# A change to a kernel

A Trainium2 kernel in raw Bass. Each change is traced through the code before it is run; then its result is given, and at the end why.

## The inputs

From the reference program:

~~~python
kernel_name = 'mk_decoder_preln_d1_seqx_r4_0c82c5'
~~~

The reference program's inputs, by name, type and shape:

~~~text
x: float32 [16, 128, 256]
ctx_1024: float32 [16, 128, 256]
mask_1x1xSxS2_bk0: bool [1, 1, 128, 128]
L0_attn_W_Q: float32 [16, 64, 256]
L0_attn_b_Q: float32 [16, 64]
L0_attn_W_K: float32 [16, 64, 256]
L0_attn_b_K: float32 [16, 64]
L0_attn_W_V: float32 [16, 64, 256]
L0_attn_b_V: float32 [16, 64]
L0_attn_W_O: float32 [16, 256, 64]
L0_attn_b_O: float32 [256]
L0_xattn_Wq: float32 [256, 256]
L0_xattn_bq: float32 [256]
L0_xattn_Wk: float32 [256, 256]
L0_xattn_bk: float32 [256]
L0_xattn_Wv: float32 [256, 256]
L0_xattn_bv: float32 [256]
L0_xattn_Wo: float32 [256, 256]
L0_xattn_bo: float32 [256]
L0_ffn_gate_w: float32 [8, 256]
L0_ffn_gate_b: float32 [8]
L0_ffn_rms_w: float32 [8]
L0_ffn_w1: float32 [8, 256, 512]
L0_ffn_b1: float32 [8, 512]
L0_ffn_w2: float32 [8, 512, 256]
L0_ffn_b2: float32 [8, 256]
~~~

## The kernel

This version passes the check below. Parts that the changes do not touch are left out, as marked.

~~~python
# ... lines 1 to 6 stand in the diff
F32R = mybir.dt.float32r
U8 = mybir.dt.uint8
ALU = mybir.AluOpType
ACT = mybir.ActivationFunctionType
AX = mybir.AxisListType
P = 128
D = 256
KD = D // P
GROUPS = 4
TILES = 4
GT = TILES * P
QUADS = 16
PERIOD = QUADS
HEADS = 16
DH1, DH2 = 64, 16
CHUNKS1 = HEADS * DH1 // P
EXPERTS, HID = 8, 512
MCH = EXPERTS * HID // P
EARLY = 9
PIECE = 512
# ... lines 27 to 35 left out
def nth(count, ph, g, i):
    return count.credit + GROUPS * sum(count.per[:ph]) + g * count.per[ph] + i + 1
# ... lines 38 to 46 left out
QK = Count(0, (16, 4, 0))
QK_F1 = Count(1, (16, 4, 0))
KHALF = Count(0, (8, 0, 0))
VJ = Count(0, (16, 2, 0))
VJ_F1 = Count(1, (16, 2, 0))
OPROJ = Count(2, (8, 2, 0))
GRP = Count(0, (1, 1, 1))
GRP_F1 = Count(1, (1, 1, 1))
CTX = Count(0, (0, 1, 0))
MSTEP = Count(0, (0, 0, MCH))
MSTEP_F2 = Count(2, (0, 0, MCH))
MSTEP_F4 = Count(4, (0, 0, MCH))
def xte(ph, g, k):
    return (g if ph == 1 else g + GROUPS if ph == 2 else 0) * KD + k + 1
def xpe(ph, g, i):
# ... lines 62 to 69 stand in the diff
        def sb(name, shape, dt):
            return ctx.enter_context(nc.sbuf_tensor(name, shape, dt))
        def bank(name):
            return ctx.enter_context(nc.psum_tensor(name, [P, 512], F32))
        def sem(name):
            return ctx.enter_context(nc.semaphore(name))
        arena = sb("arena", [P, MCH * 2 * PIECE], F32R)
        work = (N1 + N2) * 2 * PIECE
        def piece(i, lo, k, a, b):
            at = i * 2 * PIECE + lo * PIECE + k * 256
            return arena[:, at + a:at + b]
        def region(cols):
            nonlocal work
            at = work
            work += cols
            return arena[:, at:at + cols]
        V = region(4096).rearrange("p (r t h s c) -> p r t h s c", r=2, t=TILES, h=4, s=2)
        K = region(4096).rearrange("p (r s b h c) -> p r s b h c", r=2, s=2, b=TILES, h=2)
        Q = region(2048).rearrange("p (r s c) -> p r s c", r=2, s=2)
        AT = region(2048).rearrange("p (r s c) -> p r s c", r=2, s=2)
        assert work == MCH * 2 * PIECE
        KEYS = (N1 + N2) * 2 * PIECE + 4096
        KP = arena[:, KEYS:KEYS + 2048].rearrange("p (r s c) -> p r s c", r=2, s=2)
        KS = arena[0:96, 4096:12288].rearrange("p (r u h t) -> p r u h t", r=2, u=4, h=2)
        QS = arena[0:96, 12288:16384].rearrange("p (r u t) -> p r u t", r=2, u=4)
# ... lines 95 to 100 left out
        probs = sb("probs", [P, 4, 512], F32)
# ... lines 102 to 131 left out
        stage = nc.dram_tensor("stage", (2, 2, 2, P, GT), F32, kind="Internal").ap()
        A0, A1, S0, S1, T, O, Y0, Y1 = (bank(n) for n in ("A0", "A1", "S0", "S1", "T", "O", "Y0", "Y1"))
        S, Y = (S0, S1), (Y0, Y1)
        H = (A0, A1, S0, S1)
# ... lines 136 to 174 left out
        qk_hi = sem("qk_hi")
        qk_lo = sem("qk_lo")
        v_ps = sem("v_ps")
        v_hi = sem("v_hi")
        v_lo = sem("v_lo")
# ... lines 180 to 197 left out
        h_hi = sem("h_hi")
        h_lo = sem("h_lo")
        f2_ps = sem("f2_ps")
        lg_ps = sem("lg_ps")
        lg_v = sem("lg_v")
        lg_a = sem("lg_a")
        lg_pow = sem("lg_pow")
        lg_exp = sem("lg_exp")
        fin = sem("fin")
        y_half = sem("y_half")
        x_gated = sem("x_gated")
        k_zero = sem("k_zero")
        k_staged = [sem("k_staged0"), sem("k_staged1")]
        q_staged = [sem("q_staged0"), sem("q_staged1")]
        kq_in = [sem("kq_in0"), sem("kq_in1")]
        kq_first = sem("kq_first")
        sp_gate = sem("sp_gate")
        ng_done = sem("ng_done")
        pe_gate = sem("pe_gate")
        dve_gate = sem("dve_gate")
        pool_gate = sem("pool_gate")
        LGV = 12
        XT_AT = 3
        SCORES = (7, 11)
        BOTH = (0, 1)
# ... lines 223 to 229 stand in the diff
              {12: [(0, (0,))], 13: [(0, (1,))], 14: [(1, (0,))], 15: [(1, (1,))]})
        XT1 = ((3, 4), (2, 3))
        ALL = tuple(range(TILES))
        STATS1 = ({0: ALL}, {-6: ALL[:2], -5: ALL[2:]})
        AGGR1 = (0, -4)
        NORM1 = ({1: ALL}, {-1: ALL[:2], 0: ALL[2:]})
        NORM_PARTED = {-3: ALL[:2], -2: ALL[2:]}
        PARTS_AT = -1
        BIAS_AT = (14, 17)
        RESIDUAL1 = (QUADS + 6, QUADS + 1)
        CROSS = ((0, 1), (0, 0), (1, 0), (1, 1))
        def opening(g):
            return isinstance(g, int) and g == 0
        def parted(ph, g):
            return ph == 0 and not opening(g) or ph == 1 and opening(g)
        def tokens_t(ph, g):
            if ph == 0:
                return XT if g % 2 else CT[0]
            return XA if ph == 1 and opening(g) else XT
        def steps(name, ph, g, v, lag=0):
            v -= lag
            ahead = ph == 2 or ph == 1 and g > 0
            if name == "exp":
                q = v - SCORES[ph]
                if ph == 1:
                    q -= not (opening(g) and q == 0)
                    if opening(g) and q == 0 and v > SCORES[ph]:
                        return []
                return [(q,)] if 0 <= q < QUADS else []
            if name == "quad":
                q = v - SCORES[ph]
                return [(q,)] if 0 <= q < QUADS else []
            if name in ("qk", "v"):
                if ph == 0:
                    j = v - XT_AT - 1
                    if opening(g) and v < 8:
                        jobs = (QK_OPEN if name == "qk" else V_OPEN).get(v, ())
                        return [(i, BOTH) for i in jobs]
                    return [(j, BOTH)] if 0 <= j < 16 else []
                jobs = (QK1 if name == "qk" else V1)[g > 0]
# ... lines 270 to 280 left out
            if name in ("residual", "bias"):
                at = QUADS - 1 if ph == 0 else RESIDUAL1[g == GROUPS - 1]
                if name == "residual":
                    if ph == 0 and g == GROUPS - 1:
                        half = v - SCORES[ph] - at
                        return [((half,),)] if half in BOTH else []
                    return [(BOTH,)] if v - SCORES[ph] == at else []
                if ph == 0:
                    return [(BIAS_AT.index(v + lag),)] if v + lag in BIAS_AT else []
                part = v - SCORES[ph] - at - ((2, 0)[g == GROUPS - 1] if ph == 1 else 1)
                return [(part,)] if 0 <= part < 2 else []
            if ph == 1 and opening(g) and name in ("xp", "xp_out", "stats", "norm", "aggr"):
                v -= SKIP
# ... lines 294 to 314 left out
            if name == "b2":
                return [()] if ph == 0 and opening(g) and v == 10 else []
            if name == "blank":
                return [()] if ph == 1 and opening(g) and v == SCORES[1] else []
            if name == "ctx":
                if ph == 1 and opening(g):
# ... lines 321 to 323 left out
        def run(order, does, ph, g, earlier, slots=PERIOD, later=()):
            skip = SKIP if ph == 1 and opening(g) else 0
            for n in range(skip, slots):
                kind = min(ph, 1)
                if ph == 0 and opening(g) and n < SCORES[0]:
                    kind = 2
                if ph == 0 and opening(g) and n == SCORES[0] + 1:
# ... lines 331 to 333 left out
                for name, what, lags in order[kind if kind < len(order) else 0]:
                    for p, gg, v in [(*e, n - skip + (i + 1) * PERIOD) for i, e in reversed([*enumerate(earlier)])] \
                            + [(ph, g, n)] + [(*e, n - PERIOD + (SKIP if e == (1, 0) else 0)) for e in later]:
# ... lines 337 to 349 left out
                    later=((1, g + 1) if g + 1 < GROUPS else (2, 0),))
            run(order, does, 2, 0, ((1, GROUPS - 1), (1, GROUPS - 2)), DRAIN)
        DRAIN = 20
        OPEN = 5
        MIXED = (7, 11)
        FIRST_EXPERTS = (4, 5, 6, 7, 12, 13)
        LEAD = len(FIRST_EXPERTS)
        UP_AHEAD = {11: (0,), 12: (1,), 13: (2,), 14: (3,), 16: (4,)}
        GELU_AHEAD = (0, 1)
        LOW_AHEAD = (0, 1)
        def raw_expert(m):
            return early[m % 3] if m < EARLY else wst[:, m % 4, :]
        def v2(job):
# ... lines 363 to 369 stand in the diff
            return WEIGHTS.index(i) + 1
        def w_piece(j):
            return WEIGHTS[j]
        def weight_ready(eng, j):
            i = WEIGHTS[j]
            if i in BY_DVE:
                eng.wait_ge(w_split, BY_DVE.index(i) + 1)
            else:
                eng.wait_ge(w_low, BY_POOL.index(i) + 1)
        def weight_slots(g, n):
            return {(0, 0): (1,), (0, 1): (0,), (0, 2): (2,), (0, 4): (5, 6), (0, 6): (4, 3),
                    (0, 9): (9,), (0, 10): (10,), (0, 11): (8,), (0, 12): (7,), (0, 13): (13,),
                    (0, 14): (14,), (1, 0): (12,), (1, 1): (11,), (1, 2): (15,), (1, 4): (16,), (1, 6): (17,), (1, 8): (18,),
# ... lines 383 to 387 left out
        def bank_qk(ph, g, job):
            if ph == 0:
                return {0: Y0, 1: S1, 3: Y1}.get(job, A0) if opening(g) else A0
            return bank1(g, job)
        def acc_v(g, job):
            if opening(g) and job == 1:
                return O[:, 0:D]
            return A1[:, D:2 * D] if opening(g) and job == 3 else A1[:, 0:D]
        PE_ORDER = (
            (("scores", "quad", (0, 0)), ("proj", "proj", (4, 6)),
             ("pv", "quad", (2, 5)), ("transpose", "quad", (1, 3)), ("xp", "xp", (0, 0)),
             ("v", "v", (0, 0)), ("qk", "qk", (0, 0))),
            (("pv", "quad", (2, 5)), ("scores", "quad", (0, 0)), ("proj", "proj", (4, 6)),
             ("xt1", "xt1", (0, 0)), ("v", "v", (0, 0)), ("qk", "qk", (0, 0)),
             ("xt0", "xt0", (0, 0)), ("transpose", "quad", (1, 3))),
            (("xt1", "xt1", (0, 0)), ("qk", "qk", (0, 0)), ("v", "v", (0, 0)), ("xt0", "xt0", (0, 0))),
            (("scores", "quad", (0, 0)), ("proj", "proj", (4, 6)), ("pv", "quad", (2, 5)),
             ("transpose", "quad", (1, 3)), ("v", "v", (0, 0)), ("qk", "qk", (0, 0))),
            (("scores", "quad", (0, 0)), ("proj", "proj", (4, 6)), ("v", "v", (0, 0)),
             ("pv", "quad", (2, 5)), ("transpose", "quad", (1, 3))))
        ACT_ORDER = (
            (("probs", "quad", (2, 4)), ("xp", "xp_out", (0, 0)), ("v", "v_out", (0, 0)),
             ("qk", "qk_out", (0, 0)), ("weight", "weight", (0, 0)), ("b2", "b2", (0, 0)),
             ("exp", "exp", (0, 0)), ("out", "quad", (2, 5))),
            (("probs", "quad", (2, 4)), ("out", "quad", (2, 5)), ("v", "v_out", (0, 0)),
             ("exp", "exp", (0, 0)), ("xt1", "xt1_out", (0, 0)), ("qk", "qk_out", (0, 0)),
             ("xt0", "xt0_out", (0, 0))),
            (("xt1", "xt1_out", (0, 0)), ("qk", "qk_out", (0, 0)), ("v", "v_out", (0, 0)),
             ("xt0", "xt0_out", (0, 0)), ("weight", "weight", (0, 0))),
            (("probs", "quad", (2, 4)), ("v", "v_out", (0, 0)), ("exp", "exp", (0, 0)),
             ("out", "quad", (2, 5)), ("qk", "qk_out", (0, 0))),
            (("probs", "quad", (2, 4)), ("v", "v_out", (0, 0)), ("exp", "exp", (0, 0)),
             ("out", "quad", (2, 5))))
        DVE_ORDER = (
            (("inverse", "quad", (1, 2)), ("out", "quad", (3, 5)), ("probs", "quad", (2, 4)),
# ... lines 423 to 429 stand in the diff
            (("xt1", "xt1_out", (0, 0)), ("qk", "qk_out", (0, 0)), ("v", "v_out", (0, 0)),
             ("stats", "stats", (0, 0)), ("aggr", "aggr", (0, 0)), ("norm", "norm", (0, 0)),
             ("xt0", "xt0_out", (0, 0))),
            (("inverse", "quad", (1, 2)), ("out", "quad", (3, 5)), ("probs", "quad", (2, 4)),
             ("max", "quad", (0, 0)), ("v", "v_out", (0, 0)), ("qk", "qk_out", (0, 0)),
             ("residual", "residual", (4, 6)), ("stats", "stats", (0, 0)), ("aggr", "aggr", (0, 0)),
             ("norm", "norm", (0, 0))),
            (("inverse", "quad", (1, 2)), ("max", "quad", (0, 0)), ("out", "quad", (3, 5)),
             ("probs", "quad", (2, 4)), ("v", "v_out", (0, 0)), ("stats", "stats", (0, 0))),
            (("inverse", "quad", (1, 2)), ("v", "v_out", (0, 0)), ("qk", "k_out", (0, 0)),
             ("max", "quad", (0, 0)), ("qk", "q_out", (0, 0))))
        POOL_ORDER = (
            (("normalise", "quad", (1, 2)), ("out_hi", "quad", (3, 5)), ("out_low", "quad", (3, 6)),
             ("bias", "bias", (4, 6)), ("aggr", "aggr", (0, 0)),
             ("ctx", "ctx", (0, 0))),
            (("normalise", "quad", (1, 2)), ("out_hi", "quad", (3, 5)), ("out_low", "quad", (3, 6)),
# ... lines 446 to 448 left out
            (("normalise", "quad", (1, 2)), ("out_hi", "quad", (3, 5)), ("out_low", "quad", (3, 6)),
             ("bias", "bias", (4, 6)), ("aggr", "aggr", (0, 0)),
             ("ctx", "ctx", (0, 0))),
            (("normalise", "quad", (1, 2)), ("blank", "blank", (0, 0)), ("out_hi", "quad", (3, 5)),
             ("out_low", "quad", (3, 6)), ("ctx", "ctx", (0, 0))))
        block = ctx.enter_context(nc.Block())
        @block.sync
        def _(sp):
            def tokens(g):
                sp.dma_start(xs[:, TILES * g:TILES * (g + 1), :], x[g]).then_inc(x_in, 16)
            def context(g):
                sp.dma_start(craw[:, :].rearrange("p (k t) -> p k t", k=KD),
                             ctxT[g]).then_inc(c_in, 16)
            for t in range(2):
                sp.dma_start(xs[:, t:t + 1, :], x[0][:, t:t + 1, :]).then_inc(x_tile[t], 16)
            for i in range(4):
                sp.dma_start(wst[:, i, :], pieces[w_piece(i)]).then_inc(w_in[i], 16)
            for j in range(4, N1 + N2):
                weight_ready(sp, j - 4)
                sp.dma_start(wst[:, j % 4, :], pieces[w_piece(j)]).then_inc(w_in[j % 4], 16)
# ... lines 469 to 472 left out
            def experts(g):
                for j in range(4):
                    m = 4 * g + j
                    if isinstance(g, int) and m == EARLY:
                        sp.wait_ge(pv_ps, nth(SLOT_F2, 1, GROUPS - 1, QUADS - 1))
                    if not isinstance(g, int) or m >= EARLY:
                        sp.wait_ge(e_split, m - 3)
                    elif m >= 3:
                        sp.wait_ge(e_split, m - 2)
                    sp.dma_start(raw_expert(m) if isinstance(g, int) else wst[:, j, :],
                                 pieces[N1 + N2 + m]).then_inc(w_in[j], 16)
            def stack_free(g, r):
                if opening(g):
                    if r:
                        sp.wait_ge(oproj, nth(OPROJ, 0, GROUPS - 1, CHUNKS1 - 1))
                    else:
                        sp.wait_ge(k_zero, 2)
                        sp.wait_ge(qk_ps, nth(QK, 0, GROUPS - 1, 15))
                else:
                    sp.wait_ge(scores_ps, nth(SLOT, 1, g, 8 * r + 7 - QUADS))
# ... lines 493 to 509 stand in the diff
                    stack_free(g, r)
# ... lines 511 to 519 stand in the diff
                sp.wait_ge(q_staged[r], STAGED * (g + 1))
                for i, s in enumerate((0, 0, 1)):
# ... lines 522 to 534 stand in the diff
                    for u in range(PAIRS_FIRST):
                        sp.dma_start(QS[32 * i:32 * i + 32, 0, u, :].bitcast(F32),
                                     Q[32 * u:32 * u + 32, 0, s, :].bitcast(F32)).then_inc(kq_first, 16)
            for g in range(GROUPS):
                if g + 1 < GROUPS:
# ... lines 540 to 551 stand in the diff
                    stack_keys(0, 1)
                    stack_queries(0, 1)
                else:
                    for r, is_key in CROSS:
                        (stage_keys if is_key else stage_queries)(g, r)
                        (stack_keys if is_key else stack_queries)(g, r)
            sp.wait_ge(c_lo, nth(CTX, 1, GROUPS - 1, 0))
            for g in range(4):
                experts(g)
            with sp.Fori(4, MCH // 4) as g:
                experts(g)
            for g in range(GROUPS):
                for j in range(2):
                    sp.wait_ge(fin, 2 * g + j + 1)
                    sp.dma_start(out[g][:, 2 * j:2 * j + 2, :], yo[:, 2 * j:2 * j + 2, :]).then_inc(out_dma, 16)
            sp.wait_ge(out_dma, GROUPS * 32)
        @block.tensor
        def _(pe):
            def three(acc, lhs, rhs, first=True, last=True, shared=False):
                for i, (a, b) in enumerate(((0, 0), (0, 1), (1, 0))):
                    mm = pe.matmul(acc, lhs[a], rhs[b], start=first and i == 0,
                                   stop=last and i == 2, skip_group_check=shared)
                return mm
            def tokens_done(ph, g, k):
                if parted(ph, g):
                    pe.wait_ge(xp_lo, xpe(ph, g, 3))
                else:
# ... lines 579 to 590 stand in the diff
                    pe.wait_ge(qk_lo, nth(QK_F1, 1, g, i - 2))
            def project_qk(ph, g, job, halves):
                if ph == 0:
                    c, is_k = job // 2, (job + 1) % 2
                    i, col, src, bank = 4 * (c // 2) + is_k, (c % 2) * P, tokens_t(ph, g), bank_qk(ph, g, job)
                    if not (opening(g) and job < 4):
                        pe.wait_ge(qk_lo, nth(QK_F1, ph, g, job - 2 if opening(g) and job == 4 else job - 1))
                    if job == 0:
                        if opening(g):
                            keep_busy(5)
                        else:
                            tokens_done(ph, g, KD - 1)
                else:
                    c, is_k = CROSS[job]
                    i, col, src, bank = N1 + is_k, c * P, CT[g % 2] if is_k else tokens_t(1, g), bank1(g, job)
                    if 0 in halves:
                        bank_free(g, job)
                    if is_k:
# ... lines 609 to 612 left out
                for k in halves:
                    if ph == 0 and opening(g) and job == 0:
# ... lines 615 to 619 left out
            def project_v(ph, g, job, halves):
                if ph == 0:
                    if opening(g) and job == 2:
                        pe.wait_ge(v_lo, nth(VJ_F1, ph, g, 0))
                    elif not (opening(g) and job < 4):
                        pe.wait_ge(v_lo, nth(VJ_F1, ph, g, job - 1))
# ... lines 626 to 637 left out
                weight_ready(pe, w_order(i) - 1)
                for t, acc in tiles:
                    for k in range(KD):
                        mm = three(acc,
                                   [src[:, s, k, t * P:(t + 1) * P] for s in (0, 1)],
                                   [piece(i, s, k, 0, D) for s in (0, 1)],
                                   k == 0, k == KD - 1)
                if 1 in halves:
                    mm.then_inc(v_ps, 1)
            def scores(ph, g, n):
                c = n // 2
                if ph == 0 and n % 2 == 0:
                    pe.wait_ge(qk_lo, nth(QK_F1, ph, g, 2 * c + 1))
# ... lines 651 to 657 stand in the diff
                if ph == 1:
                    pe.sem_inc(pe_gate, 1)
                    pe.matmul(S[n % 2][:, :].rearrange("p (u c) -> p u c", u=4), identr[:, :],
                              dropped[:, :].unsqueeze(1).to_broadcast([P, 4, P]),
                              start=True, stop=True, skip_group_check=True)
                for j in range(2):
                    b = 2 * (n % 2) + j if ph == 0 else n % 4
                    acc, at = S[n % 2][:, 256 * j:256 * (j + 1)], slice(b * P, (b + 1) * P)
                    if ph == 0:
                        r = c % 2
                        mm = three(acc, [Q[:, r, s, at] for s in (0, 1)],
                                   [K[:, r, s, b, :, :].rearrange("p h c -> p (h c)") for s in (0, 1)])
                    else:
                        r, u = n // 8, n % 8 // 4 * 2 + j
                        mm = pe.matmul(acc.rearrange("p (h c) -> p h c", h=2), QS[:, r, u, at],
                                       KS[:, r, u, :, at], start=False, stop=True, skip_group_check=True)
                mm.then_inc(scores_ps, 1)
            def transpose_probs(ph, g, n):
                pe.wait_ge(normed, nth(SLOT, ph, g, n))
                pe.wait_ge(pt_lo, nth(SLOT_F1, ph, g, n - 1))
                for u in range(4):
                    mm = pe.transpose(T[:, u * P:(u + 1) * P], probs[:, n % 4, u * P:(u + 1) * P],
                                      ident[:, :])
                mm.then_inc(pt_ps, 1)
            def probs_v(ph, g, n):
# ... lines 683 to 686 left out
                if ph == 0:
                    cp = c // 2
                    if n % 4 < 2:
                        pe.wait_ge(v_lo, nth(VJ_F1, ph, g, 4 * cp + 2 * (n % 2) + 1))
# ... lines 691 to 699 left out
                else:
                    if n in (0, 2):
                        pe.wait_ge(v_lo, nth(VJ_F1, ph, g, n // 2))
                    r, i, b = n // 8, n % 8 // 4, n % 4
                    for u in range(4):
                        mm = pe.matmul(O[32 * u:32 * u + 32, b * P:(b + 1) * P],
                                       V2[:, b, 4 * r + u, 32 * i:32 * i + 32],
                                       probs[:, n % 4, u * P:(u + 1) * P],
                                       start=i == b == 0, stop=i == 1, skip_group_check=True)
                mm.then_inc(pv_ps, 1)
            def project_out(ph, g, c, tiles):
# ... lines 711 to 717 left out
                if c == 0:
                    if ph == 0 and opening(g):
# ... lines 720 to 729 left out
            def transpose_tokens(ph, g, banks, free, halves=range(KD)):
                by_tile = ph == 0 and opening(g)
                if not by_tile:
                    pe.wait_ge(ln_x, nth(GRP, ph, g, 0))
                for k in halves:
                    if free[k]:
                        pe.wait_ge(*free[k])
# ... lines 737 to 742 left out
                        mm = pe.transpose(banks[k][:, t * P:(t + 1) * P], xn[:, t, k * P:(k + 1) * P],
                                          ident[:, :])
                    mm.then_inc(xt_ps, 1)
            def transpose_part(ph, g, i):
                pe.wait_ge(ln_x, nth(GRP, ph, g, 0))
                pe.wait_ge(v_lo, nth(VJ_F1, 0, g - 1 if ph == 0 else GROUPS - 1, 10 + i))
                pe.wait_ge(xp_lo, xpe(ph, g, i - 1))
                for j in range(2):
                    t, k = i // 2 * 2 + j, i % 2
                    mm = pe.transpose(A1[:, D + j * P:D + (j + 1) * P], xn[:, t, k * P:(k + 1) * P],
                                      ident[:, :])
                mm.then_inc(xp_ps, 1)
            def transpose_group(ph, g, k):
# ... lines 756 to 762 stand in the diff
            def keep_busy(count):
                for _ in range(count):
                    pe.matmul(S0[:, :].rearrange("p (u c) -> p u c", u=4), ones[:, :],
                              ones[:, :].unsqueeze(1).to_broadcast([P, 4, P]), start=True, stop=True)
            def sum_b2(ph, g, n):
                if ph == 0 and opening(g) and n == 8:
                    pe.wait_ge(b2_split, 2)
                    for i in range(2):
                        mm = pe.matmul(Y0[:, 0:D], ones[0:EXPERTS, :], b2half[:, i, :], start=i == 0, stop=i == 1)
                    mm.then_inc(b2_ps, 1)
            pe.wait_ge(warm, 1)
            keep_busy(20)
            pe.wait_ge(ready, 2)
# ... lines 776 to 844 left out
        def _(act):
# ... lines 846 to 850 left out
            at = 2 * D + 2 * EXPERTS
            act.dma_start(b2raw[:, :], rows[0:1, at:at + EXPERTS * D].rearrange("o (e d) -> (o e) d", e=EXPERTS)
# ... lines 853 to 859 left out
            def part_hi(ph, g, i):
                cols, k = slice(i // 2 * D, i // 2 * D + D), i % 2
                act.wait_ge(xp_ps, xpe(ph, g, i))
                act.wait_ge(v_ps, nth(VJ, 0, g - 1 if ph == 0 else GROUPS - 1, 11 + i))
                if ph == 0 and g >= 2:
                    act.wait_ge(qk_ps, nth(QK, 0, g - 2, 15))
                    act.wait_ge(v_ps, nth(VJ, 0, g - 2, 15))
                if ph == 1:
                    act.wait_ge(qk_ps, nth(QK, 0, GROUPS - 1, 11))
                act.activation(tokens_t(ph, g)[:, 0, k, cols], A1[:, D:2 * D], ACT.Copy).then_inc(xp_hi, 1)
            def weight_hi(i):
                j = w_order(i) - 1
                act.wait_ge(w_in[j % 4], 16 * (j // 4 + 1))
                scale = (DH1 ** -0.5 if i < N1 and i % 4 == 0 else DH2 ** -0.5 if i == N1 else 1.0)
                act.activation(arena[:, i * 2 * PIECE:i * 2 * PIECE + PIECE], wst[:, j % 4, :], ACT.Copy,
                               scale=scale).then_inc(w_hi, 1)
            def qk_evac(ph, g, job):
                if ph == 0:
                    c, is_k, bank = job // 2, (job + 1) % 2, bank_qk(ph, g, job)
                else:
                    (c, is_k), bank = CROSS[job], bank1(g, job)
                if ph == 0 and job == 0 and opening(g):
                    act.wait_ge(ready_b, 2)
                    act.wait_ge(ready, 3)
                if ph == 1 and g > 0:
                    act.wait_ge((k_staged if is_k else q_staged)[c], STAGED * g)
                if ph == 1 and g == 0 and job == 2:
                    act.wait_ge(scores_ps, nth(SLOT, 0, GROUPS - 1, QUADS - 1))
                act.wait_ge(qk_ps, nth(QK, ph, g, job))
                if not is_k:
                    col = (BQ1 if ph == 0 else BQ2) + c
                    last = act.activation(Q[:, c % 2, 0, :], bank[:, :], ACT.Identity,
                                          bias=bias[:, col:col + 1])
                elif ph == 0:
                    for h in range(2):
                        rows_ = slice(h * DH1, (h + 1) * DH1)
                        last = act.activation(K[rows_, c % 2, 0, :, h, :],
                                              bank[rows_, :].rearrange("p (b c) -> p b c", b=TILES),
                                              ACT.Identity, bias=bias[rows_, BK1 + c:BK1 + c + 1])
                        if h == 0:
                            last.then_inc(k_half, 1)
                else:
                    last = act.activation(KP[:, c, 0, :], bank[:, :], ACT.Identity,
                                          bias=bias[:, BK2 + c:BK2 + c + 1])
                last.then_inc(qk_hi, 1)
            def v_evac(ph, g, job):
                act.wait_ge(v_ps, nth(VJ, ph, g, 3 if ph == 0 and opening(g) and job == 2 else job))
                if ph == 0:
                    cp, t = job // 4, job % 4
                    if t == 0 and (cp > 1 or not opening(g)):
# ... lines 910 to 912 left out
                else:
# ... lines 914 to 917 left out
                    act.activation(v2(job), v2_raw(g, job), ACT.Copy).then_inc(v_lo, 1)
            def xt_evac(ph, g, k):
                tokens_hi(ph, g, (A1, A0), (k,))
            def exp_probs(ph, g, n):
# ... lines 922 to 926 left out
                for u in range(4):
                    last = act.activation(probs[:, n % 4, u * P:(u + 1) * P],
# ... lines 929 to 931 left out
            def probs_hi(ph, g, n):
# ... lines 933 to 938 left out
                else:
                    act.activation(probs[:, n % 4, :], T[:, :], ACT.Copy).then_inc(pt_lo, 1)
# ... lines 941 to 947 left out
            def expert_hi(m):
                at = m * 2 * PIECE
                act.wait_ge(w_in[m % 4], 16 * ((N1 + N2 + m) // 4 + 1))
                act.activation(arena[:, at:at + PIECE], raw_expert(m), ACT.Copy).then_inc(e_hi, 1)
            def hidden(g, m):
# ... lines 953 to 956 left out
                act.activation(probs[:, m % 4, :], H[m % 4][:, :], ACT.Gelu,
                               bias=bias[:, B1 + m:B1 + m + 1]).then_inc(act_done, 1)
            def weights(ph, g, n):
# ... lines 960 to 967 left out
                if ph == 0:
                    if opening(g) and n == 15:
                        act.activation(gate[:, :, 0, :], gst[:, :].rearrange("p (k e) -> p k e", k=KD),
                                       ACT.Copy).then_inc(g_hi, 1)
            attentions(act, ACT_ORDER, {
                "exp": exp_probs, "probs": probs_hi, "out": out_first, "qk": qk_evac, "v": v_evac,
# ... lines 974 to 976 left out
            def experts(g):
                last = isinstance(g, int) and g == GROUPS - 1
                for m in range(MCH):
# ... lines 980 to 983 left out
                    act.activation(PT[:, m % 2, 0, :], probs[:, m % 4, :], ACT.Copy).then_inc(h_hi, 1)
# ... lines 985 to 996 left out
        def _(dve):
# ... lines 998 to 1012 left out
            def ln_apply(ph, g, tiles):
# ... lines 1014 to 1016 left out
                elif not (ph == 0 and g == 0):
                    dve.wait_ge(xt_ps, xte(0, 0, KD - 1) if ph == 0 else xte(ph, g, -1))
                for t in tiles:
# ... lines 1020 to 1024 left out
                    if ph == 0 and opening(g) and t < TILES - 1:
# ... lines 1026 to 1028 left out
            def tokens_lo(ph, g, banks, halves=range(KD)):
                for k in halves:
                    dve.wait_ge(xt_hi, xte(ph, g, k))
                    to = tokens_t(ph, g)
                    last = dve.tensor_tensor(to[:, 1, k, :], banks[k][:, :], to[:, 0, k, :].bitcast(F32),
                                             ALU.subtract)
                    last.then_inc(xt_lo, 1)
            def part_lo(ph, g, i):
                cols, k, to = slice(i // 2 * D, i // 2 * D + D), i % 2, tokens_t(ph, g)
                dve.wait_ge(xp_hi, xpe(ph, g, i))
                sub_lo(to[:, 1, k, cols], A1[:, D:2 * D], to[:, 0, k, cols], xp_lo)
            def weight_lo(i):
                dve.wait_ge(w_hi, w_order(i))
                scale = (DH1 ** -0.5 if i < N1 and i % 4 == 0 else DH2 ** -0.5 if i == N1 else 1.0)
                at = i * 2 * PIECE
                dve.scalar_tensor_tensor(arena[:, at + PIECE:at + 2 * PIECE],
                                         wst[:, (w_order(i) - 1) % 4, :], scale,
                                         arena[:, at:at + PIECE].bitcast(F32), ALU.mult,
                                         ALU.subtract).then_inc(w_split, 1)
            def qk_low(ph, g, job):
                if ph == 0:
                    c, is_k, bank = job // 2, (job + 1) % 2, bank_qk(ph, g, job)
                else:
                    (c, is_k), bank = CROSS[job], bank1(g, job)
                if ph == 0 and is_k:
                    dve.wait_ge(k_half, nth(KHALF, ph, g, c))
                else:
                    dve.wait_ge(qk_hi, nth(QK, ph, g, job))
                if not is_k:
                    col = (BQ1 if ph == 0 else BQ2) + c
                    last = dve.scalar_tensor_tensor(Q[:, c % 2, 1, :], bank[:, :], bias[:, col:col + 1],
                                                    Q[:, c % 2, 0, :].bitcast(F32), ALU.add, ALU.subtract)
                elif ph == 0:
                    for h in range(2):
                        rows_ = slice(h * DH1, (h + 1) * DH1)
                        if h == 1:
                            dve.wait_ge(qk_hi, nth(QK, ph, g, job))
# ... lines 1066 to 1070 left out
                else:
                    last = dve.scalar_tensor_tensor(KP[:, c, 1, :], bank[:, :], bias[:, BK2 + c:BK2 + c + 1],
                                                    KP[:, c, 0, :].bitcast(F32), ALU.add, ALU.subtract)
                last.then_inc(qk_lo, 1)
            def v_low(ph, g, job):
                if ph == 0:
                    dve.wait_ge(v_hi, nth(VJ, ph, g, 3 if opening(g) and job == 2 else job))
                    r, t = job // 4 % 2, job % 4
                    sub_lo(V[:, r, t, :, 1, :], acc_v(g, job).rearrange("p (h c) -> p h c", h=4),
                           V[:, r, t, :, 0, :], v_lo)
# ... lines 1081 to 1094 left out
            def probs_low(ph, g, n):
# ... lines 1096 to 1098 left out
                elif n % 2 == 0:
                    dve.wait_ge(pt_ps, nth(SLOT_F4, ph, g, n))
                    dve.tensor_copy(probs[:, n % 4, :], T[:, :]).then_inc(pt_lo, 1)
            def out_sum(ph, g, n):
# ... lines 1103 to 1114 left out
                elif n % 8 == 7:
# ... lines 1116 to 1120 left out
            def add_residual(ph, g, halves):
# ... lines 1122 to 1124 left out
                for j in halves:
                    at = g * TILES + 2 * j
                    dst = xs[:, bass.ds(at, 2), :] if not isinstance(at, int) else xs[:, at:at + 2, :]
# ... lines 1128 to 1131 left out
            def stats(ph, g, tiles):
                first = ph == 0 and opening(g)
                if ph == 0 and not first:
                    dve.wait_ge(x_in, (GROUPS - 1) * 16)
                elif ph > 0:
# ... lines 1137 to 1145 left out
            def xt_low(ph, g, k):
                tokens_lo(ph, g, (A1, A0), (k,))
            def hidden_lo(g, m):
                dve.wait_ge(h_hi, nth(MSTEP, 2, g, m))
                sub_lo(PT[:, m % 2, 1, :], probs[:, m % 4, :], PT[:, m % 2, 0, :], h_lo)
            def expert_lo(m):
                at = m * 2 * PIECE
                dve.wait_ge(e_hi, m + 1)
                sub_lo(arena[:, at + PIECE:at + 2 * PIECE], raw_expert(m), arena[:, at:at + PIECE],
                       e_split)
            def weights(ph, g, n):
# ... lines 1157 to 1164 left out
                if ph == 0 and opening(g):
# ... lines 1166 to 1171 left out
            attentions(dve, DVE_ORDER, {
                "max": row_max, "inverse": row_inverse, "probs": probs_low, "out": out_sum,
# ... lines 1174 to 1176 left out
            def gating(g, step):
# ... lines 1178 to 1192 left out
                elif step == 1:
                    after(1)
                    dve.tensor_tensor(lg[:, 1, :], lg[:, 0, :], lg[:, 0, :], ALU.mult).then_inc(lg_v, 1)
                elif step == 2:
                    after(2)
                    dve.tensor_reduce(gs[:, 0, :], l3(1), axis=AX.X, op=ALU.add).then_inc(lg_v, 1)
                elif step == 3:
# ... lines 1200 to 1202 left out
                elif step == 4:
                    dve.wait_ge(lg_pow, g + 1)
                    dve.tensor_tensor(l3(1), l3(0), col(2), ALU.mult).then_inc(lg_v, 1)
                elif step == 5:
                    after(5)
                    dve.tensor_tensor(l3(2), l3(1), row(1), ALU.mult).then_inc(lg_v, 1)
                elif step == 6:
                    after(6)
                    dve.tensor_reduce(gs[:, 3, :], l3(2), axis=AX.X, op=ALU.max).then_inc(lg_v, 1)
                elif step == 7:
                    after(7)
                    dve.tensor_tensor(l3(3), l3(2), col(3), ALU.subtract).then_inc(lg_v, 1)
                elif step == 8:
                    dve.wait_ge(lg_exp, g + 1)
                    dve.tensor_reduce(gs[:, 4, :], l3(4), axis=AX.X, op=ALU.add).then_inc(lg_v, 1)
                elif step == 9:
                    after(9)
                    dve.reciprocal(gs[:, 5, :], gs[:, 4, :]).then_inc(lg_v, 1)
                elif step == 10:
                    after(10)
                    dve.tensor_scalar(gs[:, 6, :], gs[:, 5, :], 1e-6, None, ALU.add).then_inc(lg_v, 1)
                elif step == 11:
                    after(11)
                    dve.reciprocal(gs[:, 3, :], gs[:, 6, :]).then_inc(lg_v, 1)
                elif step == 12:
                    after(12)
                    dve.tensor_tensor(gs[:, 7, :], gs[:, 5, :], gs[:, 3, :], ALU.mult).then_inc(ng_done, 1)
            def tokens(g, t):
                at = g * TILES + t
                return xs[:, at, :] if isinstance(at, int) else \
                    xs[:, bass.ds(at, 1), :].rearrange("p a d -> p (a d)")
# ... lines 1234 to 1288 left out
        def _(pool):
            for s, c in ((pt_ps, 4), (exped, 2), (pv_ps, 2), (pt_lo, 1), (o_sum, 1), (o_lo, 2), (oproj, 2),
                         (qk_lo, 1), (v_lo, 1), (y_read, 1), (act_done, 4), (h_lo, 4), (f2_ps, 2)):
# ... lines 1292 to 1304 left out
            def weight_low(i):
                raw = wst[:, (w_order(i) - 1) % 4, :]
                at = i * 2 * PIECE
                pool.wait_ge(w_hi, w_order(i))
                pool.tensor_tensor(arena[:, at + PIECE:at + 2 * PIECE], raw,
                                   arena[:, at:at + PIECE].bitcast(F32), ALU.subtract).then_inc(w_low, 1)
# ... lines 1311 to 1315 left out
            def normalise(ph, g, n):
                pool.wait_ge(inverted, nth(SLOT, ph, g, n))
                p3 = probs[:, n % 4, :].rearrange("p (u c) -> p u c", u=4)
# ... lines 1319 to 1324 left out
            def out_hi(ph, g, n):
                if ph == 0 or n % 8 == 7:
                    i, to, raw = out_split(ph, g, n)
# ... lines 1328 to 1331 left out
                    pool.tensor_copy(to[:, 0, :], raw).then_inc(o_hi, 1)
            def out_low(ph, g, n):
                if ph == 0 or n % 8 == 7:
                    i, to, raw = out_split(ph, g, n)
                    pool.wait_ge(o_hi, nth(SPLIT, ph, g, i))
                    pool.tensor_tensor(to[:, 1, :], raw, to[:, 0, :].bitcast(F32),
                                       ALU.subtract).then_inc(o_lo, 1)
            def out_bias(ph, g, part):
# ... lines 1340 to 1345 left out
                at = g * TILES + 2 * part
                dst = xs[:, at:at + 2, :] if isinstance(at, int) else xs[:, bass.ds(at, 2), :]
# ... lines 1348 to 1351 left out
            def split_context(ph, g, to, part):
                k = part % 2
                raw, hi, lo = (craw[:, k * GT:(k + 1) * GT], CT[to % 2][:, 0, k, :],
                               CT[to % 2][:, 1, k, :])
                if part == 0:
                    pool.wait_ge(c_in, nth(CTX, 1, to, 0) * 16)
                    if to == 0:
                        pool.wait_ge(qk_ps, nth(QK, 0, GROUPS - 2, 15))
                        pool.wait_ge(v_ps, nth(VJ, 0, GROUPS - 2, 15))
                    if to == 1:
                        pool.wait_ge(scores_ps, nth(SLOT, 0, GROUPS - 1, QUADS - 1))
                    if to > 1:
                        pool.wait_ge(qk_ps, nth(QK, 1, to - 2, 3))
                        pool.wait_ge(v_ps, nth(VJ, 1, to - 2, 1))
# ... lines 1366 to 1370 left out
                if part == 2:
                    pool.wait_ge(c_hi, nth(CTX, 1, to, 0))
                rest = pool.tensor_tensor(lo, raw, hi.bitcast(F32), ALU.subtract)
                if part == 3:
                    rest.then_inc(c_lo, 1)
            def blank_keys(half):
                if half == 0:
                    pool.wait_ge(oproj, nth(OPROJ, 0, GROUPS - 1, 5))
                    pool.wait_ge(qk_ps, nth(QK, 1, 0, 2))
                at = 8192 + 2048 * half
                pool.memset(arena[:, at:at + 2048].bitcast(F32), 0.0).then_inc(k_zero, 1)
            def once(ph, g, n):
                if (ph, g, n) == (0, 2, 2):
                    pool.wait_ge(w_low, len(BY_POOL))
                    pool.wait_ge(w_split, len(BY_DVE))
# ... lines 1386 to 1394 stand in the diff
                        split_context(0, g, 0, n - 5)
                    for i in weight_slots(g, n - 1):
                        if i in BY_POOL:
                            if i == 5:
                                pool.wait_ge(qk_lo, nth(QK_F1, 0, 0, 0))
                            weight_low(i)
                if (ph, n) == (0, 3) and opening(g):
                    split_b2()
                if (ph, n) == (0, 1) and opening(g):
                    pool.wait_ge(b_in, 64)
                    for at, w, dh in ((BQ1, 8, DH1), (BQ2, 2, DH2)):
                        pool.tensor_scalar(bias[:, at:at + w], bias[:, at:at + w], dh ** -0.5, None,
                                           ALU.mult).then_inc(ready_b, 1)
# ... lines 1408 to 1420 left out
def kernel(**inputs):
    import numpy as np
    import concourse.bacc as bacc
    from concourse.bass_utils import run_bass_kernel_spmd as run
# ... lines 1425 to 1431 left out
    by_pair = np.arange(D).reshape(2, 2, 2, 2, DH2).transpose(0, 3, 1, 2, 4).reshape(D)
# ... lines 1433 to 1461 left out
~~~

## The check

Each version is built for the chip and then run in the instruction-level simulator with its race detector on. The run must end, and the outputs must be finite and agree with the reference within bounds. A version can fail by a data race, a semaphore race, a deadlock, NaN or inf, wrong values, a read of memory that it has not written, or a refusal by the build. The simulator fills memory that was never written with NaN and refuses most reads of bytes that still belong to an earlier tile.

## Change 1, to the kernel above

~~~diff
--- before.py
+++ after.py
@@ -1,6 +1,5 @@
 from collections import namedtuple
 from contextlib import ExitStack
-import itertools
 import concourse.bass as bass
 from concourse import mybir
 F32 = mybir.dt.float32
@@ -62,8 +61,11 @@
     return (g - 1 if ph == 0 else GROUPS - 1) * 4 + i + 1
 LNST = Count(0, (TILES, TILES, TILES))
 KQ_IN = 9 * 16
-KQ_FIRST = 18 * 16
+KEYS_IN = 6 * 16
+KQ_FIRST = KEYS_IN + 6 * 16
 PAIRS_FIRST = 2
+def kq(r, g):
+    return KQ_IN * g - (KEYS_IN if r == 0 and g > 0 else 0)
 STAGED = 2 * 16
 def build(nc, x, ctxT, mask, pieces, gateT, biases, rows, out):
     with ExitStack() as ctx:
@@ -223,7 +225,7 @@
         SKIP = 4
         QK_OPEN = {4: (0, 1), 7: (2, 3)}
         V_OPEN = {4: (0,), 5: (1,), 7: (2, 3)}
-        QK1 = ({SKIP + 4: [(0, BOTH), (1, BOTH)], SKIP + 5: [(2, BOTH), (3, BOTH)]},
+        QK1 = ({SKIP + 1: [(0, BOTH)], SKIP + 4: [(1, BOTH)], SKIP + 5: [(2, BOTH), (3, BOTH)]},
                {0: [(0, (0,))], 1: [(0, (1,))], 4: [(1, (0,))], 5: [(1, (1,))],
                 6: [(2, (0,))], 7: [(2, (1,))], 8: [(3, (0,))], 11: [(3, (1,))]})
         V1 = ({SKIP + 6: [(0, BOTH)], SKIP + 7: [(1, BOTH)]},
@@ -363,7 +365,7 @@
             return V2[:, 2 * job:2 * job + 2, :, :].rearrange(
                 "p t u (h c) -> p (t u) h c", h=4)[:, :, 0:4:3, :]
         def bank1(g, i):
-            return (A0, A1)[(i + (g == 0)) % 2]
+            return (A0, A1)[i % 2]
         def v2_raw(g, job):
             return bank1(g, 4 + job)[:, :].rearrange("p (u h c) -> p u h c", h=2, c=DH2)
         def w_order(i):
@@ -423,7 +425,7 @@
              ("max", "quad", (0, 0)), ("residual", "residual", (4, 6)),
              ("v", "v_out", (0, 0)), ("xp", "xp_out", (0, 0)), ("qk", "qk_out", (0, 0)), ("stats", "stats", (0, 0)),
              ("aggr", "aggr", (0, 0)), ("norm", "norm", (0, 0))),
-            (("inverse", "quad", (1, 2)), ("probs", "quad", (2, 4)), ("out", "quad", (3, 5)),
+            (("probs", "quad", (2, 4)), ("inverse", "quad", (1, 2)), ("out", "quad", (3, 5)),
              ("v", "v_out", (0, 0)), ("max", "quad", (0, 0)), ("xt1", "xt1_out", (0, 0)),
              ("qk", "qk_out", (0, 0)), ("xt0", "xt0_out", (0, 0)), ("stats", "stats", (0, 0)),
              ("aggr", "aggr", (0, 0)), ("norm", "norm", (0, 0)), ("residual", "residual", (4, 6))),
@@ -493,17 +495,16 @@
             def stage_keys(g, r):
                 sp.wait_ge(qk_lo, nth(QK_F1, 1, g, CROSS.index((r, 1))))
                 if g > 0:
-                    sp.wait_ge(kq_in[r], KQ_IN * g)
+                    sp.wait_ge(kq_in[r], kq(r, g))
                 for s in range(2):
                     sp.dma_start(stage[r, 0, s], KP[:, r, s, :].bitcast(F32)).then_inc(k_staged[r], 16)
             def stage_queries(g, r):
                 sp.wait_ge(qk_lo, nth(QK_F1, 1, g, CROSS.index((r, 0))))
                 if g > 0:
-                    sp.wait_ge(kq_in[r], KQ_IN * g)
+                    sp.wait_ge(kq_in[r], kq(r, g))
                 for s in range(2):
                     sp.dma_start(stage[r, 1, s], Q[:, r, s, :].bitcast(F32)).then_inc(q_staged[r], 16)
             def stack_keys(g, r):
-                us = slice(PAIRS_FIRST if g == r == 0 else 0, 4)
                 if g == 0 and r == 1:
                     sp.wait_ge(k_zero, 4)
                 else:
@@ -511,9 +512,9 @@
                 sp.wait_ge(k_staged[r], STAGED * (g + 1))
                 for i, s in enumerate((0, 1, 0)):
                     for h in range(2):
-                        sp.dma_start(KS[32 * i + 16 * h:32 * i + 16 * h + 16, r, us, h, :].bitcast(F32),
-                                     stage[r, 0, s].rearrange("(u h d) t -> h d u t", h=2, d=DH2)[h][:, us, :]
-                                     ).then_inc(kq_in[r], 16)
+                        sp.dma_start(KS[32 * i + 16 * h:32 * i + 16 * h + 16, r, :, h, :].bitcast(F32),
+                                     stage[r, 0, s].rearrange("(u h d) t -> h d u t", h=2, d=DH2)[h]
+                                     ).then_inc(kq_first if g == r == 0 else kq_in[r], 16)
             def stack_queries(g, r):
                 us = slice(PAIRS_FIRST if g == r == 0 else 0, 4)
                 stack_free(g, r)
@@ -522,13 +523,6 @@
                     sp.dma_start(QS[32 * i:32 * i + 32, r, us, :].bitcast(F32),
                                  stage[r, 1, s].rearrange("(u d) t -> d u t", d=32)[:, us, :]
                                  ).then_inc(kq_in[r], 16)
-            def first_keys():
-                for i, s in ((0, 0), (2, 0), (1, 1)):
-                    sp.wait_ge((qk_hi, qk_lo)[s], nth((QK, QK_F1)[s], 1, 0, 0))
-                    for u, h in itertools.product(range(PAIRS_FIRST), range(2)):
-                        at, to = 32 * u + 16 * h, 32 * i + 16 * h
-                        sp.dma_start(KS[to:to + 16, 0, u, h, :].bitcast(F32),
-                                     KP[at:at + 16, 0, s, :].bitcast(F32)).then_inc(kq_first, 16)
             def first_queries():
                 for i, s in ((0, 0), (1, 0), (2, 1)):
                     sp.wait_ge((qk_hi, qk_lo)[s], nth((QK, QK_F1)[s], 1, 0, 1))
@@ -540,12 +534,10 @@
                     sp.wait_ge(c_lo, nth(CTX, 1, g, 0))
                     context(g + 1)
                 if g == 0:
-                    stack_free(0, 0)
-                    first_keys()
                     stage_keys(0, 0)
+                    stack_keys(0, 0)
                     first_queries()
                     stage_queries(0, 0)
-                    stack_keys(0, 0)
                     stack_queries(0, 0)
                     stage_queries(0, 1)
                     stage_keys(0, 1)
@@ -579,12 +571,12 @@
                     pe.wait_ge(xt_lo, xte(ph, g, k))
             def bank_free(g, i):
                 if g > 0 and i == 0:
-                    pe.wait_ge(v_lo, nth(VJ_F1, 1, g - 1, g == 1))
+                    pe.wait_ge(v_lo, nth(VJ_F1, 1, g - 1, 0))
                 elif g == 0 and i == 0:
+                    pe.wait_ge(qk_lo, nth(QK_F1, 0, GROUPS - 1, 15))
+                elif g == 0 and i == 1:
                     pe.wait_ge(v_lo, nth(VJ_F1, 0, GROUPS - 1, 15))
                     pe.wait_ge(xp_lo, xpe(1, g, 3))
-                elif g == 0 and i == 1:
-                    pe.wait_ge(qk_lo, nth(QK_F1, 0, GROUPS - 1, 15))
                 elif g > 0 and i < 3:
                     pe.wait_ge(xt_lo, xte(1, g, i - 1))
                 else:
@@ -651,7 +643,7 @@
                 if ph == 1 and g == 0 and n == 0:
                     pe.wait_ge(kq_first, KQ_FIRST)
                 elif ph == 1 and n % 8 == (4 if g == 0 and n < 8 else 0):
-                    pe.wait_ge(kq_in[n // 8], KQ_IN * (g + 1))
+                    pe.wait_ge(kq_in[n // 8], kq(n // 8, g + 1))
                 if ph == 1 and n == 0 and opening(g):
                     pe.wait_ge(ready_v, 2)
                 pe.wait_ge(exped, nth(SLOT_F2, ph, g, n - 2))
@@ -756,7 +748,7 @@
                 if ph == 0 and opening(g):
                     free = (None, None)
                 elif ph == 1 and g > 0:
-                    free = ((v_lo, nth(VJ_F1, 1, g - 1, g > 1)), (qk_lo, nth(QK_F1, 1, g, 0)))
+                    free = ((v_lo, nth(VJ_F1, 1, g - 1, 1)), (qk_lo, nth(QK_F1, 1, g, 0)))
                 else:
                     free = ((v_lo, nth(VJ_F1, ph, g, -1)), (qk_lo, nth(QK_F1, ph, g, -1)))
                 transpose_tokens(ph, g, (A1, A0), free, (k,))
@@ -1386,9 +1378,9 @@
                     pool.memset(wst[:, :, :], 0.0).then_inc(v_zero, 1)
                 if ph == 1 and opening(g) and n == SCORES[1]:
                     blank_keys(1)
-                if ph == 1 and opening(g) and n - SKIP in (2, 3):
+                if ph == 1 and opening(g) and n - SKIP in (0, 1):
                     pool.wait_ge(oproj, nth(OPROJ, 0, GROUPS - 1, 3))
-                    at = 4096 + 2048 * (n - SKIP - 2)
+                    at = 4096 + 2048 * (n - SKIP)
                     pool.memset(arena[:, at:at + 2048].bitcast(F32), 0.0).then_inc(k_zero, 1)
                 if ph == 0:
                     if g == GROUPS - 1 and 5 <= n < 9:
~~~

### Trace

1. Hunks in order.
   - `itertools` import removed.
   - `KEYS_IN` = 96 and a helper `kq(r, g)` are added, and `KQ_FIRST` becomes 192.
   - `QK1[0]`: job 0 of phase 1, group 0 moves from slot SKIP+4 = 8 to SKIP+1 = 5.
   - `bank1`: group 0 now uses A0 for even i.
   - DVE order for phase 1: `probs` goes before `inverse`.
   - `stage_keys` and `stage_queries` wait for `kq(r, g)`.
   - `stack_keys` writes all four u. For g = r = 0 it increments `kq_first`.
   - `first_keys` is removed, and the sp order for g = 0 becomes stage, stack, first queries.
   - `bank_free` swaps its g = 0 cases, and for g > 0, i = 0 it waits for V job 0.
   - `scores` waits for `kq(...)`.
   - `transpose_group` waits for V job 1.
   - The two Pool memsets of arena 4096..8191 move from n = 6, 7 to n = 4, 5.

2. Do the DMA counts agree? `stack_keys(0, 0)` issues 3·2 = 6 DMAs, giving 96 on `kq_first`. `first_queries` issues 3·2 = 6, giving another 96. The total of 192 equals `KQ_FIRST`. `stack_queries(0, 0)` gives 48 on `kq_in[0]`, and `kq(0, 1)` = 144 − 96 = 48. Group 1 adds 144, making 192, and `kq(0, 2)` = 288 − 96 = 192. Group 3 ends at 480 = `kq(0, 4)`. For r = 1 the count is 144 per group, as before. Every count is met only by full increments.

3. Can `stage_keys(1, 0)` overwrite `stage[0, 0]` while `stack_keys(0, 0)` still reads it, since `kq_in[0]` ≥ 48 no longer counts the keys? It also waits for `qk_lo` of job 0, group 1. That job is in PE slot 0 of group 1, after `scores(1, 0, 0)`, which waited `kq_first` ≥ 192. The chain PE, ACT, DVE, sp orders it, so there is no race here.

4. Is `stack_free(0, 0)` lost for `first_queries`? `stack_keys(0, 0)` takes the else branch and calls `stack_free(g, r)` before `first_queries`. The wait is kept.

5. How do phase 0, group 3 and phase 1, group 0 line up? `run` loops `range(skip, slots)` with skip = 4 and gives the earlier group v = `n - skip + (i + 1) * PERIOD`. Group 3 of phase 0 ends its own run at v = 15, and phase 1 slot n = 4 gives it v = 16. So n = 5 is v = 17, n = 6 is v = 18, n = 7 is v = 19 and n = 8 is v = 20.

6. When is the last phase 0 QK job issued? `steps` gives `j = v - XT_AT - 1` = v − 4 for `qk`, so job 13 falls at v = 17 (n = 5), job 14 at n = 6 and job 15 at n = 7.

7. What does the moved job wait for? `project_qk(1, 0, 0, BOTH)` has 0 in halves, so it calls `bank_free(0, 0)`. The new text is `pe.wait_ge(qk_lo, nth(QK_F1, 0, GROUPS - 1, 15))` = 1 + 48 + 15 + 1 = 65. The credit of 1 comes from Pool (`(qk_lo, 1)`), and the other 64 come from the 4·16 phase 0 jobs. At n = 5 PE has issued at most job 13 of group 3, so with both later jobs missing `qk_lo` can reach at most 1 + 48 + 14 = 63. Jobs 14 and 15 sit behind this wait in PE's own program, at n = 6 and 7. No phase 1 job can supply the increments, because this is the first one.

8. Did the old text have the same problem? Job 0 stood at n = 8, after job 15 at n = 7, and job 1 with the `qk_lo` wait stood there too. So the old count was reachable. Could the order inside slot 5 rescue the new one? No, because job 15 is two whole slots later. PE blocks for ever.

9. Do the Pool memsets have a like fault? At n = 4 Pool waits `oproj` for chunk 3 of group 3. `scores` uses `c = n // 2`, so chunk 3 takes quads 6 and 7. `out_low` has lag 3 in phase 0, so quad 7 falls at v = 7 + 7 + 3 = 17, which is Pool slot n = 5, behind the memset. PE's transpose of quad 9, at n = 5, also needs `normed` from Pool's slot 5. `project_out`'s own waits and the proj step are in lines left out, but its lag of 4 puts quad 7 at v = 18, n = 6. This is a second cycle: Pool waits for PE work that needs later Pool work. The old slot n = 6 came after quad 7's `out_low`.

10. Is the earlier KP write safe? `KEYS` = (N1+N2)·1024 + 4096, exactly where `K` begins, so `KP[:, 0, 0, :]` lies on K's r = 0 half. Chunk 6 keys are QK job 12, issued at v = 16, and are read by quads 12 and 13 at v = 19 and 20 (n = 7, 8). `qk_evac(1, 0, 0)` shows only a `qk_ps` wait for job 0. If job 0 really ran at n = 5, ACT would overwrite keys that are still needed. Step 7's wait stops the program before that write, so this fault is masked.

11. The remaining places are bank reuse. Group 0 V job 0 uses `bank1(0, 4)` = A0 and job 1 uses A1. Group 1 QK job 0 on A0 waits for V job 0, and the k = 0 transpose into A1 waits for V job 1. Each wait names the bank's last reader. The `v_lo` and `xp_lo` waits moved with A1 to i = 1. On DVE, the `probs` copy of quad n waits for a PE transpose that follows the inverse of n, issued one slot earlier, so the swap adds no cycle in the lines shown.

12. Weighing: the count arithmetic and bank swaps close. The moved slots do not. On every schedule the PE queue at slot 5 of phase 1, group 0 waits for `qk_lo` = 65, whose last two increments depend on matmuls later in the same queue. Pool separately waits at slot 4 for an output projection that needs its own slot 5. Both are certain cycles, and the key-overlap race lies behind them. The forecast is a deadlock at the seam between phase 0 and phase 1.

Verdict before the run: it deadlocks (chance of passing: 4 in 100).

### Result

The version deadlocked.

~~~text
DeadlockException: Deadlock detected!
simulate(): machine quiescent with 14 timeline(s) still parked — deadlock:
  Core 0: PE waits for PL, PL waits for PE.
  The program has branches, so an instruction said to be still to come may never run.
  Core 0: PE is stuck at I-3300 (EventSemaphore, just before kernel.py:671): normed (Sem133) is 57 and must be >= 58. PL I-12502 (TensorTensor, kernel.py:1311) would add 1, but comes 1 instruction after I-12500, where PL is stuck; 70 more instructions would add to it.
  Core 0: PL is stuck at I-12500 (Memset, kernel.py:1384): oproj (Sem14
~~~

## Trying a fix

Step 9: PE's quad 9 transpose needs `normed` 58, sees 57; the addition I-12502 follows PL's memset I-12500, stuck on `oproj` (the message is cut there). Restore the memsets' slots; return job 0 to SKIP + 4 too, as steps 7 and 10 require.

~~~diff
--- before.py
+++ after.py
@@ -226,5 +226,5 @@
         QK_OPEN = {4: (0, 1), 7: (2, 3)}
         V_OPEN = {4: (0,), 5: (1,), 7: (2, 3)}
-        QK1 = ({SKIP + 1: [(0, BOTH)], SKIP + 4: [(1, BOTH)], SKIP + 5: [(2, BOTH), (3, BOTH)]},
+        QK1 = ({SKIP + 4: [(0, BOTH), (1, BOTH)], SKIP + 5: [(2, BOTH), (3, BOTH)]},
                {0: [(0, (0,))], 1: [(0, (1,))], 4: [(1, (0,))], 5: [(1, (1,))],
                 6: [(2, (0,))], 7: [(2, (1,))], 8: [(3, (0,))], 11: [(3, (1,))]})
@@ -1379,7 +1379,7 @@
                 if ph == 1 and opening(g) and n == SCORES[1]:
                     blank_keys(1)
-                if ph == 1 and opening(g) and n - SKIP in (0, 1):
+                if ph == 1 and opening(g) and n - SKIP in (2, 3):
                     pool.wait_ge(oproj, nth(OPROJ, 0, GROUPS - 1, 3))
-                    at = 4096 + 2048 * (n - SKIP)
+                    at = 4096 + 2048 * (n - SKIP - 2)
                     pool.memset(arena[:, at:at + 2048].bitcast(F32), 0.0).then_inc(k_zero, 1)
                 if ph == 0:
~~~

At n = 6 the memset follows quad 7's `out_low`. At n = 8 job 0 follows job 15 and, on PE, `scores` of quad 13, so `qk_lo` can reach 65 and KP is written after its old keys are read. The swapped banks, the staged keys and the DVE order stay and have yet to run. Their counts close on paper; a bank wait among the left-out lines is the main risk. Chance of passing: 84 in 100.

The patched version passed the check.

The run confirms that the memset cycle is gone and that the swapped banks, staged keys and DVE order pass with it. The patch cures the fault but gives up the earlier blanking and the earlier job 0, both parts of the change. No run tested the job 0 line alone, so its need rests on the trace's counts. The patched version was not run on a chip.

## Why change 1 failed

An instruction behind a blocked one in the same queue cannot free it. The rule follows from the code's program order. Before the change the memsets stood in Pool's slots 6 and 7, behind quad 7's `out_low` and quad 9's `normalise` in slot 5, so PE could reach the projection. A chip would hang too: the Trainium skill's page "Debugging Trainium Hangs" lists unsatisfiable semaphore waits as a cause.

The trace in hindsight. The forecast of a deadlock was right, and step 9 decided it: its slots for `out_low` and for quad 9's transpose recount. Its projection timing leaned on left-out lines.

Step 12 is false in "On every schedule the PE queue at slot 5 of phase 1, group 0 waits for `qk_lo` = 65": in the run PE stopped at quad 9's transpose. The count in steps 6 to 8 holds (65 needed, at most 63 reachable), but the run did not reach that wait; the patched version lacks that cycle.

Step 11 is false for phase 1, whose order changed, if "issued one slot earlier" is read of the inverse: the inverse has lag 2 there and the `probs` copy lag 4, so the inverse comes two slots earlier. The transpose, with lag 3, is the one that comes one slot earlier.

Step 3 is loose in "That job is in PE slot 0 of group 1": `QK1` puts the job's first half in slot 0 and its second in slot 1. Both come after `scores(1, 0, 0)`, so the order it draws stands.

Step 10's overlap of `KP` with live keys was not run, since the memset cycle stopped the program ahead of step 7's wait; the patched version has job 0 back at slot 8, behind the scores that read those keys.

To carry over. When a wait moves to an earlier slot of an interleaved schedule, convert the slot to the step number `v` of each group in flight. Check that everything the wait needs from its own engine is issued before it, and that the work it waits for on another engine does not stand behind a wait that only later work of the waiting engine can meet.
